# Recommendation model: embedding lookups, pairwise dots and a three-layer top network

A Trainium2 kernel in raw Bass, and a series of changes to it. Each change is traced through the code, then its result is given.

The kernel works through 16 tiles of 128 samples in four blocks. In each block some features are gathered by Pool's indirect DMA and turned by TensorE transposes in three rotating `short_bank` PSUM banks, while the others are looked up by multiplying one-hot matrices, made by DVE and ACT, with tables split into a high and a low part. `combined` holds all vectors of a tile; TensorE forms the pairwise dots in the same `short_bank` banks, ACT copies them to SBUF, and SP, joined by ACT for the last tile, stores and reloads them through DRAM as input of the three matrix layers. SP also streams ids, tables, dense columns and weights into a few reused places. Each engine runs its own fixed instruction list, and counting semaphores such as `half_done`, `table_high`, `look_moved` and `dots_copied` order the reuse of every place and bank.

## The inputs

The reference program's inputs, by name, type and shape:

~~~text
r_dense_features: float32 [2048, 128]
ids: int32 [2048, 26]
tbl_0: float32 [1250, 128]
tbl_1: float32 [1000, 128]
tbl_2: float32 [1250, 128]
tbl_3: float32 [12500, 128]
tbl_4: float32 [1250, 128]
tbl_5: float32 [1000, 128]
tbl_6: float32 [125000, 128]
tbl_7: float32 [1000, 128]
tbl_8: float32 [1250, 128]
tbl_9: float32 [1000, 128]
tbl_10: float32 [12500, 128]
tbl_11: float32 [1250, 128]
tbl_12: float32 [1250, 128]
tbl_13: float32 [1250, 128]
tbl_14: float32 [1250, 128]
tbl_15: float32 [1250, 128]
tbl_16: float32 [1250, 128]
tbl_17: float32 [1000, 128]
tbl_18: float32 [1250, 128]
tbl_19: float32 [1250, 128]
tbl_20: float32 [1000, 128]
tbl_21: float32 [1250, 128]
tbl_22: float32 [1000, 128]
tbl_23: float32 [12500, 128]
tbl_24: float32 [1000, 128]
tbl_25: float32 [1000, 128]
W_top1: float32 [607, 512]
b_top1: float32 [512]
W_top2: float32 [512, 256]
b_top2: float32 [256]
W_top3: float32 [256, 1]
~~~

## The kernel

This version passes the check below. Parts that the changes do not touch are left out, as marked.

~~~python
from contextlib import ExitStack
import numpy as np
import concourse.bass as bass
from concourse import mybir
F32, F32R, I32 = mybir.dt.float32, mybir.dt.float32r, mybir.dt.int32
ALU = mybir.AluOpType
RELU, ABS = mybir.ActivationFunctionType.Relu, mybir.ActivationFunctionType.Abs
P = 128
BATCH, D, FEATURES = 2048, 128, 26
TILES = BATCH // P
PER_BLOCK = 4
BLOCKS = TILES // PER_BLOCK
LAST = BLOCKS - 1
COLS = PER_BLOCK * P
PER_HALF = 2
HALF_COLS = PER_HALF * P
VECTORS = FEATURES + 1
REACH = (VECTORS - 1) // 2
PAIRS = VECTORS * REACH
H1, H2 = 512, 256
LAYER1, LAYER2 = H1 // P, H2 // P
TABLE_ROWS = [1250, 1000, 1250, 12500, 1250, 1000, 125000, 1000, 1250, 1000, 12500, 1250, 1250, 1250, 1250, 1250, 1250,
              1000, 1250, 1250, 1000, 1250, 1000, 12500, 1000, 1000]
SLOT_FEATURES = [6, 3, 10, 23, 2, 4, 8, 11, 12, 13, 14, 15, 16, 18, 19, 21, 1, 5, 7, 9, 17, 20, 0, 22, 24, 25]
SLOT_VECTORS = [0] + [f + 1 for f in SLOT_FEATURES]
GATHERED = [18, 14, 16, 16]
MOST_GATHERED = max(GATHERED)
IN_BLOCK = [FEATURES - n for n in GATHERED]
BLOCK_OF = [m for m in range(BLOCKS) for _ in range(IN_BLOCK[m])]
LOOKS = len(BLOCK_OF)
FIRST_LOOK = [sum(IN_BLOCK[:m]) for m in range(BLOCKS + 1)]
SLOT_ORDER = [list(reversed(range(8))), [4, 5, 6, 7, 0, 1, 2, 3, 8, 9, 10, 11], list(reversed(range(10))), list(range(10))]
LOOK_SLOT = [slot for order in SLOT_ORDER for slot in order]
LOOK_FEATURE = [SLOT_FEATURES[GATHERED[m] + LOOK_SLOT[s]] for s, m in enumerate(BLOCK_OF)]
ROWS_K = 125
ROWS_SPRAY = ROWS_K - ROWS_K % 16
CHUNKS = [TABLE_ROWS[f] // ROWS_K for f in LOOK_FEATURE]
TABLE_PLACES = 4
HOT_PLACES = 20
ID_PLACES = 6
LOOK_PLACES = 17
SPLIT_AHEAD = 2
AGAIN = [m > 0 and s - FIRST_LOOK[m] < TABLE_PLACES for s, m in enumerate(BLOCK_OF)]
TABLE_PLACE = []
for s, m in enumerate(BLOCK_OF):
    TABLE_PLACE.append(s if s < TABLE_PLACES else TABLE_PLACE[2 * FIRST_LOOK[m] - 1 - s if AGAIN[s] else s - TABLE_PLACES])
HIGH, LOW = range(2)
GROUPS = [[4, 4, 4, 3, 3], [4, 4, 3, 3], [4, 4, 4, 4], [4, 4, 4, 4]]
IN_QUAD = 4
QUADS = P // IN_QUAD
ROW_TILES = 2
AT_ONCE = 2
SQUARE = AT_ONCE * VECTORS
HALF_P = P // AT_ONCE
SPAN = P // IN_QUAD
LOADED = VECTORS + SPAN
PER_BANK = 8
FILLS = QUADS // PER_BANK
WRAPPED = VECTORS + REACH
F_PER_K = P // REACH
K_PAIRS = F_PER_K * REACH
K_TILES = 1 + PAIRS // K_PAIRS
PAIR_SLICES = K_TILES - 1
STORES = 2 * IN_QUAD
PAIR_LOADS = PAIR_SLICES * IN_QUAD
WEIGHT_LOADS = 7
SHORT_BANKS, LOOK_BANKS, OUT_BANKS = 3, 2, 2
ROW_COLS = {8: 0, 10: 16}
UNITS = [(m, 0, COLS) for m in range(LAST)] + [(LAST, 0, HALF_COLS), (LAST, HALF_COLS, HALF_COLS + P),
                                               (LAST, HALF_COLS + P, COLS)]
STORED = [(t, PER_HALF) for t in range(0, TILES - PER_HALF, PER_HALF)] + [(TILES - 2, 1), (TILES - 1, 1)]
OUTS = LAYER1 + LAYER2 + 1
FIRST, SECOND, THIRD = range(LAYER1), range(LAYER1, LAYER1 + LAYER2), LAYER1 + LAYER2
HALVES_AFTER = [[7, 6, 6, 5], [6, 5, 5, 4], [6, 5, 5, 4]]
OUTS_AFTER = [4, 6, 7, 7]
FIRST_MOVES = [6, 9, 8, 8]
PART_PAIRS = [(HIGH, HIGH), (HIGH, LOW), (LOW, HIGH)]
SPLIT_WEIGHTS = 2
SPLIT_BESIDE = 2
ACT_HOTS = [1, 2, 4, 5, 7]
LOOKS_BEFORE_TURN = 7
START_IDS_AHEAD = 5
DENSE_AFTER = 1
HIGH_PAIR = 6
def high_after(s):
    if s == HIGH_PAIR + 1:
        return []
    return [s + SPLIT_AHEAD, s + SPLIT_AHEAD + 1] if s == HIGH_PAIR else [s + SPLIT_AHEAD]
def group_slots(t, g):
    sizes = GROUPS[t // PER_BLOCK]
    first = sum(sizes[:g])
    return range(first, first + sizes[g])
def n_groups(t):
    return len(GROUPS[t // PER_BLOCK])
def groups_by(t):
    return sum(n_groups(i) for i in range(t + 1))
def evens_by(t):
    return sum((n_groups(i) + 1) // 2 for i in range(t + 1))
def odds_by(t):
    return sum(n_groups(i) // 2 for i in range(t + 1))
def turn_use(t, g):
    return groups_by(t - 1) + t * FILLS + g
def fill_use(t, b):
    return groups_by(t) + t * FILLS + b
def gathered_by(t, g):
    return sum(len(group_slots(i, g)) for i in range(t % ROW_TILES, t + 1, ROW_TILES) if g < n_groups(i))
def halves(s):
    c = CHUNKS[s]
    return [range(c // 2), range(c // 2, c)]
def splits_by(s):
    return AGAIN[:s + 1].count(False)
def loads_by(s):
    return sum(TABLE_PLACE[i] == TABLE_PLACE[s] and not AGAIN[i] for i in range(s + 1))
def look_place(s):
    m = BLOCK_OF[s]
    return (LOOK_PLACES - IN_BLOCK[m] if m % 2 == 0 else 0) + LOOK_SLOT[s]
def block_before(s):
    return next((BLOCK_OF[i] for i in reversed(range(FIRST_LOOK[BLOCK_OF[s]])) if look_place(i) == look_place(s)), None)
def chunks_before(s):
    return sum(CHUNKS[:s])
HALF_ENDS = [chunks_before(s) + part[-1] + 1 for s in range(LOOKS) for part in halves(s)]
def runs_of(s, h):
    part = halves(s)[h]
    place, n = (chunks_before(s) + part[0]) % HOT_PLACES, len(part)
    first = min(n, HOT_PLACES - place)
    return [run for run in ((part[0], first, place), (part[0] + first, n - first, 0)) if run[1]]
def by_act(half):
    s, h = divmod(half, 2)
    return h == 1 and s in ACT_HOTS
def hots_by_act(half):
    return sum(by_act(i) for i in range(half + 1))
def hots_by_dve(half):
    return half + 1 - hots_by_act(half)
def halves_beside(t, g):
    before = 2 * IN_BLOCK[0] + sum(HALVES_AFTER[i // PER_BLOCK][i % PER_BLOCK] for i in range(t - 1))
    beside = HALVES_AFTER[(t - 1) // PER_BLOCK][(t - 1) % PER_BLOCK]
    return before + 1 + (g - 1) * beside // (n_groups(t + ROW_TILES) - 2)
def free_places(half):
    if HALF_ENDS[half] <= HOT_PLACES:
        return 0
    last_read = HALF_ENDS[half] - 1 - HOT_PLACES
    return 1 + next(i for i, end in enumerate(HALF_ENDS) if last_read < end)
def look_steps(half):
    s, h = divmod(half, 2)
    part = list(halves(s)[h])
    return [("look", s, part[:2]), ("look", s, part[2:])]
def out_steps(v):
    return ([("product", v, i, k) for i in FIRST for k in range(K_TILES)]
            + [("product", v, i, k) for i in SECOND for k in range(LAYER1)] + [("third", v)])
def matmuls(step):
    return 2 * len(step[2]) if step[0] == "look" else 2
def merge(looks, outs, spread):
    at = [(spread * (i + 0.5) / len(looks), 0, i) for i in range(len(looks))]
    at += [((i + 0.5) / len(outs), 1, i) for i in range(len(outs))]
    return [(looks, outs)[which][i] for _, which, i in sorted(at)]
def work_after(t):
    m, u = divmod(t, PER_BLOCK)
    if m == LAST:
        half, one, two = out_steps(LAST), out_steps(LAST + 1), out_steps(LAST + 2)
        return [out_steps(LAST - 1)[:12], out_steps(LAST - 1)[12:-1], [],
                half[4:-1] + one[:2] + half[-1:] + one[2:-1] + two[:2] + one[-1:] + two[2:]][u]
    first = 2 * FIRST_LOOK[m + 1] + sum(HALVES_AFTER[m][:u])
    looks = [step for half in range(first, first + HALVES_AFTER[m][u]) for step in look_steps(half)]
    outs = out_steps(m - 1)[sum(OUTS_AFTER[:u]):sum(OUTS_AFTER[:u + 1])] if m > 0 else []
    if u == 0:
        return looks[:2 * SPLIT_BESIDE] + merge(looks[2 * SPLIT_BESIDE:], outs, 1.0)
    return merge(looks, outs, 0.8 if u == PER_BLOCK - 1 else 1.0)
def steps_after(t):
    ahead = [("turn", t + 1, g) for g in range(n_groups(t + 1))] if t + 1 < TILES else []
    m, u = divmod(t, PER_BLOCK)
    if m > 1 and u == 0:
        ahead = out_steps(m - 2)[-1:] + ahead
    if t == TILES - 2:
        ahead = ahead[:-1] + out_steps(LAST - 1)[-1:] + out_steps(LAST)[:4] + ahead[-1:]
    return ahead + work_after(t)
STEPS = [steps_after(t) for t in range(TILES)]
START = [step for half in range(2 * IN_BLOCK[0]) for step in look_steps(half)]
START[4 * LOOKS_BEFORE_TURN:4 * LOOKS_BEFORE_TURN] = [("turn", 0, g) for g in range(n_groups(0))]
def done_in(steps):
    ends = []
    for step in steps:
        if step[0] == "turn":
            ends.append(step)
        elif step[0] == "look" and step[2][-1] == CHUNKS[step[1]] - 1:
            ends.append(("look", step[1]))
        elif step[0] == "third":
            ends.append(("out", step[1], THIRD))
        elif step[0] == "product" and step[3] == (K_TILES if step[2] in FIRST else LAYER1) - 1:
            ends.append(("out", step[1], step[2]))
    return ends
ENDS = [done_in(steps) for steps in STEPS]
def looks_in(t):
    return [end[1] for end in ENDS[t] if end[0] == "look"]
def moves_by(t):
    return sum(len(move_parts(tile)) for tile in range(t + 1))
def move_parts(t):
    m, u = divmod(t, PER_BLOCK)
    return [(0, FIRST_MOVES[m]), (FIRST_MOVES[m], IN_BLOCK[m])] if u == 0 else [(0, IN_BLOCK[m])]
def out_number(v, i):
    return v * OUTS + i
def part_of(t):
    h = next(h for h, (first, tiles) in enumerate(STORED) if first <= t < first + tiles)
    return h, t - STORED[h][0]
def unit_parts(v):
    return [h for h, (first, _) in enumerate(STORED) if unit_of(first)[0] == v]
def unit_of(t):
    m, u = divmod(t, PER_BLOCK)
    v = next(v for v, (of, a, b) in enumerate(UNITS) if of == m and a <= u * P < b)
    return v, u - UNITS[v][1] // P
def unit_tiles(v):
    return (UNITS[v][2] - UNITS[v][1]) // P
def pair_rows():
    at = {}
    for a in range(VECTORS):
        for b in range(a + 1, VECTORS):
            at[a, b] = D + len(at)
    rows = []
    for f in range(VECTORS):
        for k in range(1, REACH + 1):
            pair = SLOT_VECTORS[f], SLOT_VECTORS[(f + k) % VECTORS]
            rows.append(at[min(pair), max(pair)])
    return rows
def build(nc, dense, ids, ids_by_feature, tables, W1, b1, W2, b2, W3, y):
    with ExitStack() as ctx:
        def sb(name, shape, dt=F32):
            return ctx.enter_context(nc.sbuf_tensor(name, shape, dt))
        def sem(name):
            return ctx.enter_context(nc.semaphore(name))
        def bank(name):
            return ctx.enter_context(nc.psum_tensor(name, [P, 512], F32))
# ... lines 231 to 234 left out
        for i in range(TABLE_PLACES):
            shape = [P, max(CHUNKS[s] for s in range(LOOKS) if TABLE_PLACE[s] == i), D]
            with nc.sbuf_tensor(f"whole_table{i}", shape, F32) as whole:
# ... lines 238 to 251 left out
        with nc.sbuf_tensor("dense_cols", [P, 2, COLS], F32) as dense_cols:
# ... lines 253 to 255 left out
        with nc.sbuf_tensor("pairs", [P, PAIR_SLICES, COLS], F32) as pairs:
# ... lines 257 to 259 left out
        with nc.sbuf_tensor("w1_again", [P, H1], F32) as w1_again:
# ... lines 261 to 263 left out
        with nc.sbuf_tensor("w1", [P, K_TILES, H1], F32) as w1:
# ... lines 265 to 274 left out
        block_scratch = [nc.dram_tensor(f"block_scratch{i}", (P, WRAPPED, PER_HALF * QUADS), F32).ap() for i in range(2)]
        last_scratch = [nc.dram_tensor(f"last_scratch{i}", (P, WRAPPED, STORED[2 * LAST + i][1] * QUADS), F32).ap()
# ... lines 277 to 319 left out
        def fill_bank(t, b):
            return short_bank[fill_use(t, b) % SHORT_BANKS]
        def turn_bank(t, g):
            return short_bank[turn_use(t, g) % SHORT_BANKS]
        def bank_row(c):
            return row_bank[:, ROW_COLS[c]:ROW_COLS[c] + c]
        def group_views(t, g):
            slots = group_slots(t, g)
            return (combined[:, :, 1 + slots[0]:2 + slots[-1]],
                    turn_bank(t, g)[:, 0:len(slots) * P].rearrange("d (s p) -> d p s", s=len(slots)))
        def landed(t, g):
            return gathered[t % ROW_TILES][g], 16 * gathered_by(t, g)
        def part_stored(h):
            if h < 2 * LAST:
                return scratch_stored[h % 2], STORES * 16 * (h // 2 + 1)
            return scratch_stored[2 + h - 2 * LAST], STORES * 16
        def loaded(v):
            return pairs_loaded[max(0, v - LAST + 1)], PAIR_LOADS * len(unit_parts(v)) * 16 * (v + 1 if v < LAST else 1)
        def copied(n):
            return (out_copied, n + 1) if n < LAST * OUTS else (late_copied, n + 1 - LAST * OUTS)
        def dots_of(h):
            first, tiles = STORED[h]
            at = first % PER_HALF * SQUARE * QUADS
            return all_dots[:, at:at + SQUARE * tiles * QUADS].rearrange("p (c q) -> p c q", c=SQUARE)
        def weight_parts(w):
            return w[:, 0, :], w[0:K_PAIRS, 1:K_TILES, :]
        def input_views(m):
            return [(dense_cols[:, m % 2, :], high_dense[:], low_dense[:, m % 2, :]),
                    (pairs[0:K_PAIRS], high_pairs[0:K_PAIRS], low_pairs[0:K_PAIRS])]
        def scratch_of(h):
            return block_scratch[h % 2] if h < 2 * LAST else last_scratch[h - 2 * LAST]
        def store_dots(h, j):
            to, of = scratch_of(h)[j * SPAN:(j + 1) * SPAN], dots_of(h)
            row, c = j // AT_ONCE * HALF_P + j % AT_ONCE * VECTORS, j % AT_ONCE * VECTORS
            return [(to[:, 1:VECTORS, :], of[row:row + SPAN, c + 1:c + VECTORS, :]),
                    (to[:, VECTORS:WRAPPED, :], of[row:row + SPAN, c:c + REACH, :])]
        def load_pairs(v, h, k, j):
            first, tiles = STORED[h]
            u = first - UNITS[v][0] * PER_BLOCK - UNITS[v][1] // P
            to = pairs[0:K_PAIRS, k, UNITS[v][1]:UNITS[v][2]].rearrange("p (j q) -> p j q", j=IN_QUAD)
            step = WRAPPED + 1
            at = step * F_PER_K * k + 1
            of = scratch_of(h)[j * SPAN:(j + 1) * SPAN].rearrange("f g q -> (f g) q")[at:at + step * F_PER_K]
            of = of.rearrange("(f k) q -> f k q", k=step)[:, 0:REACH]
            return to[:, j, u * QUADS:(u + tiles) * QUADS], of
        def bias_and_place(v, i):
            m, a, b = UNITS[v]
            of = out_bank[out_number(v, i) % OUT_BANKS]
            if i in FIRST:
                return bias1[:, i:i + 1], hidden1[:, i, a:b], of[:, 0:b - a]
            o = i - LAYER1
            return (bias2[:, o:o + 1],
                    hidden2[:, o, a // P:b // P, :].rearrange("h u (i j) -> h j u i", j=IN_QUAD),
                    of[:, 0:b - a].rearrange("h (j u i) -> h j u i", j=IN_QUAD, u=unit_tiles(v)))
        def result_and_place(v):
            m, a, b = UNITS[v]
            return (y_sb[:, m * PER_BLOCK + a // P:m * PER_BLOCK + b // P],
                    out_bank[out_number(v, THIRD) % OUT_BANKS][:, a // P:b // P])
        @block.sync
        def _(sp):
            def load_dense(m):
                if m > 1:
                    sp.wait_ge(out_done, out_number(m - 2, LAYER1))
                    sp.wait_ge(dense_copied, (m - 1) * PER_BLOCK)
                sp.dma_start(dense_cols[:, m % 2, :], dense[:, m * COLS:(m + 1) * COLS]).then_inc(dense_loaded[m % 2], 16)
            def load_ids(s):
                i = s % ID_PLACES
                sp.dma_start(spread_ids[:, i, :], ids_by_feature[s:s + 1, :].to_broadcast([P, COLS])).then_inc(
                    spread_loaded[i], 16)
            def load_table(s):
                i = TABLE_PLACE[s]
                t = tables[LOOK_FEATURE[s]].rearrange("(p c) d -> p c d", c=CHUNKS[s])
                for a, b in ((0, ROWS_SPRAY), (ROWS_SPRAY, ROWS_K)):
                    sp.dma_start(whole_table[i][a:b, 0:CHUNKS[s], :], t[a:b]).then_inc(table_loaded[i], 16)
            def load_ids_in_place_of(s):
                sp.wait_ge(one_hot_ready, hots_by_dve(2 * s + 1))
                if by_act(2 * s + 1):
                    sp.wait_ge(act_hot_ready, hots_by_act(2 * s + 1))
                load_ids(s + ID_PLACES)
            def load_next_table(s):
                if s + TABLE_PLACES < LOOKS and not AGAIN[s + TABLE_PLACES]:
                    sp.wait_ge(half_done, 2 * (s + 1))
                    load_table(s + TABLE_PLACES)
            def load_ahead(s):
                if s + ID_PLACES < LOOKS:
                    load_ids_in_place_of(s)
                load_next_table(s)
            def load_weights():
                sp.dma_start(w1[:, 0, :], W1[0:D, :]).then_inc(weights_loaded, 16)
                sp.dma_start(w1_again[:], W1[D + PAIRS:D + PAIRS + D, :]).then_inc(weights_loaded, 16)
                sp.dma_start(w1[0:K_PAIRS, 1:K_TILES, :],
                             W1[D:D + PAIRS, :].rearrange("(k p) n -> p k n", p=K_PAIRS)).then_inc(weights_loaded, 16)
                sp.dma_start(w2[:], W2.rearrange("(k p) n -> p k n", p=P)).then_inc(weights_loaded, 16)
                with nc.allow_non_contiguous_dma(reason="a few hundred words of biases, once"):
                    sp.dma_start(w3[:], W3.rearrange("(k p) o -> p (k o)", p=P)).then_inc(weights_loaded, 16)
                    sp.dma_start(bias1[:], b1.rearrange("(k p) -> p k", p=P)).then_inc(weights_loaded, 16)
                    sp.dma_start(bias2[:], b2.rearrange("(k p) -> p k", p=P)).then_inc(weights_loaded, 16)
            def store_part(h, samples):
                sp.wait_ge(dots_copied, sum(STORED[h]) * FILLS)
                if h > 1 and h % 2 == 0 and h < 2 * LAST:
                    sp.wait_ge(*loaded(h // 2 - 1))
                for j in samples:
                    for to, of in store_dots(h, j):
                        sp.dma_start(to, of).then_inc(part_stored(h)[0], 16)
            def load_part(h, samples):
                v = unit_of(STORED[h][0])[0]
                sp.wait_ge(*part_stored(h))
                if v > 0:
                    sp.wait_ge(out_done, out_number(UNITS[v][0] - 1, LAYER1))
                for j in samples:
                    for k in range(PAIR_SLICES):
                        to, of = load_pairs(v, h, k, j)
                        sp.dma_start(to, of).then_inc(loaded(v)[0], 16)
            sp.dma_start(all_ids[:], ids_by_tile).then_inc(ids_loaded, 16)
            for s in range(TABLE_PLACES):
                load_ids(s)
                load_table(s)
            for s in range(TABLE_PLACES, START_IDS_AHEAD):
                load_ids(s)
            for s in range(IN_BLOCK[0]):
                load_next_table(s)
                if s + START_IDS_AHEAD < ID_PLACES:
                    load_ids(s + START_IDS_AHEAD)
                else:
                    load_ids_in_place_of(s + START_IDS_AHEAD - ID_PLACES)
                if s == DENSE_AFTER:
                    load_dense(0)
            for s in range(IN_BLOCK[0] + START_IDS_AHEAD - ID_PLACES, IN_BLOCK[0]):
                load_ids_in_place_of(s)
            load_dense(1)
            for t in range(TILES):
                m, u = divmod(t, PER_BLOCK)
                looks = looks_in(t)
                last = t == TILES - 1
                ends = [h for h, part in enumerate(STORED) if t + 1 == sum(part)]
                for h in ends:
                    store_part(h, range(IN_QUAD // 2) if last else range(IN_QUAD))
                for h in ends:
                    if h % 2 == 1 or h >= 2 * LAST:
                        load_part(h, range(IN_QUAD // 2) if last else range(IN_QUAD))
                for s in looks:
                    load_ahead(s)
                if u == PER_BLOCK - 2 and m < LAST:
                    load_part(2 * m, range(IN_QUAD))
                if t == 0:
                    load_weights()
                if u == PER_BLOCK - 2 and m > 0 and m + 1 < BLOCKS:
                    load_dense(m + 1)
            sp.wait_ge(*copied(LAST * OUTS - 1))
            sp.wait_ge(*copied(len(UNITS) * OUTS - 1))
            sp.dma_start(y.rearrange("(p t) o -> p (t o)", t=TILES), y_sb[:]).then_inc(y_stored, 16)
            sp.wait_ge(y_stored, 16)
        @block.gpsimd
        def _(pool):
            def gather(t, groups):
                for g in groups:
                    for slot in group_slots(t, g):
                        nc.gpsimd.indirect_dma_start(
                            rows[:, t % ROW_TILES, slot, :], None, tables[SLOT_FEATURES[slot]][:, :],
                            bass.IndirectOffsetOnAxis(ap=all_ids[:, t, slot:slot + 1], axis=0)).then_inc(gathered[t % ROW_TILES][g], 16)
            nc.gpsimd.memset(ones[:], 1.0).then_inc(ones_ready, 1)
            nc.gpsimd.memset(identity[:], 0.0).then_inc(identity_cleared, 1)
# ... lines 482 to 488 left out
            pool.wait_ge(ids_loaded, 16)
            for t in range(ROW_TILES):
                gather(t, range(n_groups(t)))
            for t in range(TILES - ROW_TILES):
                pool.wait_ge(turned_done, groups_by(t))
                gather(t + ROW_TILES, range(1))
                for g in range(1, n_groups(t + ROW_TILES) - 1):
                    if 0 < t <= LAST * PER_BLOCK:
                        pool.wait_ge(half_done, halves_beside(t, g))
                    gather(t + ROW_TILES, range(g, g + 1))
                pool.wait_ge(dots_done, (t + 1) * FILLS - 1)
                gather(t + ROW_TILES, range(n_groups(t + ROW_TILES) - 1, n_groups(t + ROW_TILES)))
        @block.tensor
        def _(pe):
            def look_up(s, chunks):
# ... lines 504 to 509 left out
                if by_act(2 * s + h):
                    pe.wait_ge(act_hot_ready, hots_by_act(2 * s + h))
                else:
                    pe.wait_ge(one_hot_ready, hots_by_dve(2 * s + h))
                for c in chunks:
                    for part in (HIGH, LOW):
# ... lines 516 to 520 left out
            def out_use(v, i):
                return out_bank[out_number(v, i) % OUT_BANKS]
            def wait_for_bank(v, i):
                if out_number(v, i) >= OUT_BANKS:
                    pe.wait_ge(*copied(out_number(v, i) - OUT_BANKS))
# ... lines 526 to 556 left out
            def third(v):
                m, a, b = UNITS[v]
                wait_for_bank(v, THIRD)
                pe.wait_ge(*copied(out_number(v, THIRD) - 1))
                for u in range(a // P, b // P):
                    for k in range(LAYER2):
                        last = nc.tensor.matmul(out_use(v, THIRD)[:, u:u + 1], hidden2[:, k, u, :], w3[:, k:k + 1],
                                                start=(k == 0), stop=(k == LAYER2 - 1))
                last.then_inc(out_done, 1)
            def wait_for_use(n):
                before = n - SHORT_BANKS
                if before < 0:
                    return
                t = next(t for t in range(TILES) if before < fill_use(t, FILLS))
                if before >= fill_use(t, 0):
                    pe.wait_ge(dots_copied, t * FILLS + before - fill_use(t, 0) + 1)
                elif (before - turn_use(t, 0)) % 2 == 0:
                    pe.wait_ge(even_copied, evens_by(t - 1) + (before - turn_use(t, 0)) // 2 + 1)
                else:
                    pe.wait_ge(odd_copied, odds_by(t - 1) + (before - turn_use(t, 0)) // 2 + 1)
            def turn_group(t, g):
                wait_for_use(turn_use(t, g))
                if t == 0 and g == 0:
                    pe.wait_ge(constants_ready, 2 + len(chunk_row))
                pe.wait_ge(*landed(t, g))
                for q, slot in enumerate(group_slots(t, g)):
                    last = nc.tensor.transpose(turn_bank(t, g)[:, q * P:(q + 1) * P], rows[:, t % ROW_TILES, slot, :], identity[:])
                last.then_inc(turned_done, 1)
            def dot_tile(t):
                pe.wait_ge(even_copied, evens_by(t))
                pe.wait_ge(odd_copied, odds_by(t))
                pe.wait_ge(dense_copied, t + 1)
                pe.wait_ge(look_moved, moves_by(t))
                for b in range(FILLS):
                    wait_for_use(fill_use(t, b))
# ... lines 592 to 599 left out
            def work(steps):
                for kind, *of in steps:
                    if kind == "look":
                        look_up(*of)
                    elif kind == "product":
                        product(*of)
                    elif kind == "third":
                        third(*of)
                    else:
                        turn_group(*of)
            work(START)
# ... lines 611 to 614 left out
        def _(act):
            def high_part(s):
                if s >= LOOKS or AGAIN[s]:
                    return
                i, c = TABLE_PLACE[s], CHUNKS[s]
                if s >= TABLE_PLACES:
                    act.wait_ge(half_done, 2 * (s - TABLE_PLACES + 1))
                act.wait_ge(table_loaded[i], loads_by(s) * 32)
                nc.scalar.copy(high_table[i][0:ROWS_K, 0:c, :], whole_table[i][0:ROWS_K, 0:c, :]).then_inc(table_high, 1)
            def make_half(half):
                s, h = divmod(half, 2)
                act.wait_ge(spread_loaded[s % ID_PLACES], (s // ID_PLACES + 1) * 16)
                if free_places(half):
                    act.wait_ge(half_done, free_places(half))
                for c in halves(s)[h]:
                    row = chunk_row[CHUNKS[s]][:, c:c + 1]
                    last = nc.scalar.activation(one_hot[:, (chunks_before(s) + c) % HOT_PLACES, :],
                                                spread_ids[:, s % ID_PLACES, :], ABS, bias=row, scale=-1.0)
                last.then_inc(act_distances, 1)
                act.wait_ge(act_distances, hots_by_act(half))
                for c, n, place in runs_of(s, h):
                    hots = one_hot[:, place:place + n, :]
                    last = nc.scalar.activation(hots, hots, RELU, bias=ones[:, 0:1], scale=-1.0)
                last.then_inc(act_hot_ready, 1)
            def copy_look(s):
                if block_before(s) is not None:
                    act.wait_ge(look_moved, moves_by(block_before(s) * PER_BLOCK + PER_BLOCK - 1))
                act.wait_ge(half_done, 2 * (s + 1))
                nc.scalar.copy(looked_up[:, look_place(s), :], look_bank[s % LOOK_BANKS][:]).then_inc(look_copied, 1)
            def wait_for_tile(t):
                if t > 0:
                    act.wait_ge(dots_done, t * FILLS)
            def move_looks(t, first, last):
                m, u = divmod(t, PER_BLOCK)
                for a, b in move_parts(t):
                    if u == 0 and not first <= a < last:
                        continue
                    s = min(range(FIRST_LOOK[m] + a, FIRST_LOOK[m] + b), key=look_place)
                    slot, place = LOOK_SLOT[s], look_place(s)
                    act.wait_ge(look_copied, FIRST_LOOK[m] + b)
                    wait_for_tile(t)
                    nc.scalar.copy(combined[:, :, 1 + GATHERED[m] + slot:1 + GATHERED[m] + slot + b - a],
                                   looked_up[:, place:place + b - a, u * P:(u + 1) * P].rearrange("d n p -> d p n")).then_inc(
                                       look_moved, 1)
            def copy_dense(t):
                m, u = divmod(t, PER_BLOCK)
                v, place = unit_of(t)
                _, a, b = UNITS[v]
                act.wait_ge(dense_loaded[m % 2], (m // 2 + 1) * 16)
                wait_for_tile(t)
                nc.scalar.copy(
                    combined[:, :, 0].rearrange("d (i j) -> d j i", j=IN_QUAD),
                    dense_cols[:, m % 2, a:b].rearrange("d (j u i) -> d u j i", j=IN_QUAD, u=unit_tiles(v))[:, place]).then_inc(
                        dense_copied, 1)
            def copy_group(t, g):
                act.wait_ge(turned_done, groups_by(t - 1) + g + 1)
                wait_for_tile(t)
                to, of = group_views(t, g)
                nc.scalar.copy(to, of).then_inc(odd_copied, 1)
            def copy_dots(t, b):
                h, place = part_of(t)
                if h > 0 and place == 0 and b == 0:
                    act.wait_ge(*part_stored(min(h - 1, 2 * LAST)))
                act.wait_ge(dots_done, t * FILLS + b + 1)
                at = place * QUADS + b * PER_BANK
                nc.scalar.copy(dots_of(h)[:, :, at:at + PER_BANK],
                               fill_bank(t, b)[:, 0:PER_BANK * SQUARE].rearrange("p (q c) -> p c q", q=PER_BANK)).then_inc(
                                   dots_copied, 1)
            def copy_out(v, i):
                if (v, i) == (0, 0):
                    act.wait_ge(weights_loaded, WEIGHT_LOADS * 16)
                act.wait_ge(out_done, out_number(v, i) + 1)
                if i == THIRD:
                    to, of = result_and_place(v)
                    nc.scalar.copy(to, of).then_inc(out_copied, 1)
                else:
                    bias, to, of = bias_and_place(v, i)
                    nc.scalar.activation(to, of, RELU, bias=bias).then_inc(out_copied, 1)
            def high_weights():
                act.wait_ge(weights_folded, 1)
                for to, of in zip(weight_parts(high_w1), weight_parts(w1)):
                    last = nc.scalar.copy(to, of)
                last.then_inc(weights_high, 1)
            def high_inputs(m):
                act.wait_ge(*loaded(m))
                for whole, high, _ in input_views(m):
                    last = nc.scalar.copy(high, whole)
                last.then_inc(inputs_high, 1)
            def copy_ends(ends):
                for kind, *of in ends:
                    if kind == "turn":
                        t, g = of
                        if g == 0 and t > PER_BLOCK and t % PER_BLOCK == 1:
                            high_inputs(t // PER_BLOCK - 1)
                        if g == 0 and t > 0:
                            move_looks(t, 0, FIRST_MOVES[t // PER_BLOCK])
                        if g % 2 == 1:
                            copy_group(t, g)
                    elif kind == "look":
                        s, = of
                        copy_look(s)
                        m = BLOCK_OF[s]
                        for ahead in high_after(s):
                            high_part(ahead)
                        if s == FIRST_MOVES[0] - 1:
                            move_looks(0, 0, FIRST_MOVES[0])
                        if s == FIRST_LOOK[m + 1] - 1:
                            move_looks(m * PER_BLOCK, FIRST_MOVES[m], IN_BLOCK[m])
                        if s + SPLIT_AHEAD in ACT_HOTS[1:]:
                            make_half(2 * (s + SPLIT_AHEAD) + 1)
                    elif of[0] < LAST:
                        copy_out(*of)
            act.wait_ge(ones_ready, 1)
            nc.scalar.activation(first_use[:], ones[:], ABS)
            high_part(0)
            act.wait_ge(constants_ready, 2 + len(chunk_row))
            high_part(1)
            make_half(2 * ACT_HOTS[0] + 1)
            start = done_in(START)
            copy_ends(start[:LOOKS_BEFORE_TURN])
            copy_dense(0)
            copy_ends(start[LOOKS_BEFORE_TURN:])
            for t in range(TILES):
                for b in range(FILLS):
                    copy_dots(t, b)
                if t + 1 < TILES:
                    copy_dense(t + 1)
                    copy_ends(ENDS[t])
                if t == SPLIT_WEIGHTS:
                    high_weights()
            v, h = len(UNITS) - 1, len(STORED) - 1
            act.wait_ge(dots_copied, TILES * FILLS)
            for j in range(IN_QUAD // 2, IN_QUAD):
                for to, of in store_dots(h, j):
                    nc.scalar.dma_start(to, of).then_inc(part_stored(h)[0], 16)
            act.wait_ge(*part_stored(h))
            act.wait_ge(out_done, out_number(LAST - 1, LAYER1))
            for j in range(IN_QUAD // 2, IN_QUAD):
                for k in range(PAIR_SLICES):
# ... lines 754 to 756 left out
        def _(dve):
            def split_table(s):
                i, c = TABLE_PLACE[s], CHUNKS[s]
                dve.wait_ge(table_high, splits_by(s))
                nc.vector.tensor_tensor(low_table[i][0:ROWS_K, 0:c, :], whole_table[i][0:ROWS_K, 0:c, :],
                                        high_table[i][0:ROWS_K, 0:c, :], ALU.subtract).then_inc(table_split, 1)
            def make_half(half):
                s, h = divmod(half, 2)
                if h == 0:
                    dve.wait_ge(spread_loaded[s % ID_PLACES], (s // ID_PLACES + 1) * 16)
                if free_places(half):
                    dve.wait_ge(half_done, free_places(half))
                for c, n, place in runs_of(s, h):
                    last = nc.vector.tensor_tensor(
                        one_hot[:, place:place + n, :], spread_ids[:, s % ID_PLACES:s % ID_PLACES + 1, :].to_broadcast([P, n, COLS]),
                        bank_row(CHUNKS[s])[:, c:c + n].unsqueeze(2).to_broadcast([P, n, COLS]), ALU.is_equal)
                last.then_inc(one_hot_ready, 1)
                if not AGAIN[s] and (h == 0 if s < FIRST_LOOK[1] else h == 1 or by_act(half + 1)):
                    split_table(s)
            def copy_group(t, g):
                dve.wait_ge(turned_done, groups_by(t - 1) + g + 1)
                if t > 0:
                    dve.wait_ge(dots_done, t * FILLS)
                to, of = group_views(t, g)
                nc.vector.tensor_copy(to, of).then_inc(even_copied, 1)
            def copy_out(v, i):
                dve.wait_ge(out_done, out_number(v, i) + 1)
                if i == THIRD:
                    to, of = result_and_place(v)
                    nc.vector.tensor_copy(to, of).then_inc(late_copied, 1)
                else:
                    bias, to, of = bias_and_place(v, i)
                    nc.vector.tensor_scalar(to, of, bias, 0.0, ALU.add, ALU.max).then_inc(late_copied, 1)
            def fold_weights():
                dve.wait_ge(weights_loaded, WEIGHT_LOADS * 16)
                nc.vector.tensor_tensor(w1[:, 0, :], w1[:, 0, :], w1_again[:], ALU.add).then_inc(weights_folded, 1)
            def low_weights():
                dve.wait_ge(weights_high, 1)
                for to, of, high in zip(weight_parts(low_w1), weight_parts(w1), weight_parts(high_w1)):
                    last = nc.vector.tensor_tensor(to, of, high, ALU.subtract)
                last.then_inc(weights_split, 1)
            def whole_weights():
                dve.wait_ge(out_done, out_number(LAST - 1, LAYER1))
                for to, low, high in zip(weight_parts(w1), weight_parts(low_w1), weight_parts(high_w1)):
                    last = nc.vector.tensor_tensor(to, high, low, ALU.add)
                last.then_inc(weights_whole, 1)
            def low_inputs(m):
                dve.wait_ge(inputs_high, m + 1)
                for whole, high, low in input_views(m):
                    last = nc.vector.tensor_tensor(low, whole, high, ALU.subtract)
                last.then_inc(inputs_split, 1)
            def make(made, count):
                for half in range(made, min(made + count, 2 * LOOKS)):
                    if not by_act(half):
                        make_half(half)
                return min(made + count, 2 * LOOKS)
# ... lines 813 to 841 left out
_INS = (['r_dense_features', 'ids'] + [f'tbl_{i}' for i in range(FEATURES)]
        + ['W_top1', 'b_top1', 'W_top2', 'b_top2', 'W_top3'])
def kernel(**inputs):
# ... lines 845 to 849 left out
    for name in _INS:
# ... lines 851 to 864 left out
        args[name] = nc.dram_tensor("in_" + name, a.shape, mybir.dt.from_np(a.dtype), kind="ExternalInput").ap()
# ... lines 866 to 868 left out
    by_feature = nc.dram_tensor("in_ids_by_feature", a.shape, mybir.dt.from_np(a.dtype), kind="ExternalInput").ap()
    y = nc.dram_tensor("out_y", (BATCH, 1), F32, kind="ExternalOutput").ap()
# ... lines 871 to 874 left out
~~~

## The check

Each version is built for the chip and then run in the instruction-level simulator with its race detector on. The run must end, and the outputs must be finite and agree with the reference within bounds. A version can fail by a data race (a PSUM bank conflict among them), a semaphore race, a deadlock, NaN or inf, wrong values, a read of memory that it has not written, or a refusal by the build. The simulator fills memory that was never written with NaN and refuses most reads of bytes that still belong to an earlier tile.

## Change 1, to the kernel above

~~~diff
--- before.py
+++ after.py
@@ -23,29 +23,28 @@
               1000, 1250, 1250, 1000, 1250, 1000, 12500, 1000, 1000]
 SLOT_FEATURES = [6, 3, 10, 23, 2, 4, 8, 11, 12, 13, 14, 15, 16, 18, 19, 21, 1, 5, 7, 9, 17, 20, 0, 22, 24, 25]
 SLOT_VECTORS = [0] + [f + 1 for f in SLOT_FEATURES]
-GATHERED = [18, 14, 16, 16]
+GATHERED = [13, 13, 13, 13]
 MOST_GATHERED = max(GATHERED)
 IN_BLOCK = [FEATURES - n for n in GATHERED]
 BLOCK_OF = [m for m in range(BLOCKS) for _ in range(IN_BLOCK[m])]
 LOOKS = len(BLOCK_OF)
 FIRST_LOOK = [sum(IN_BLOCK[:m]) for m in range(BLOCKS + 1)]
-SLOT_ORDER = [list(reversed(range(8))), [4, 5, 6, 7, 0, 1, 2, 3, 8, 9, 10, 11], list(reversed(range(10))), list(range(10))]
-LOOK_SLOT = [slot for order in SLOT_ORDER for slot in order]
+LOOK_SLOT = [s - FIRST_LOOK[m] if m % 2 == 0 else FIRST_LOOK[m + 1] - 1 - s for s, m in enumerate(BLOCK_OF)]
 LOOK_FEATURE = [SLOT_FEATURES[GATHERED[m] + LOOK_SLOT[s]] for s, m in enumerate(BLOCK_OF)]
 ROWS_K = 125
 ROWS_SPRAY = ROWS_K - ROWS_K % 16
 CHUNKS = [TABLE_ROWS[f] // ROWS_K for f in LOOK_FEATURE]
 TABLE_PLACES = 4
 HOT_PLACES = 20
-ID_PLACES = 6
-LOOK_PLACES = 17
+ID_PLACES = 5
+LOOK_PLACES = 20
 SPLIT_AHEAD = 2
 AGAIN = [m > 0 and s - FIRST_LOOK[m] < TABLE_PLACES for s, m in enumerate(BLOCK_OF)]
 TABLE_PLACE = []
 for s, m in enumerate(BLOCK_OF):
     TABLE_PLACE.append(s if s < TABLE_PLACES else TABLE_PLACE[2 * FIRST_LOOK[m] - 1 - s if AGAIN[s] else s - TABLE_PLACES])
 HIGH, LOW = range(2)
-GROUPS = [[4, 4, 4, 3, 3], [4, 4, 3, 3], [4, 4, 4, 4], [4, 4, 4, 4]]
+GROUPS = [[4, 3, 3, 3] for _ in range(BLOCKS)]
 IN_QUAD = 4
 QUADS = P // IN_QUAD
 ROW_TILES = 2
@@ -71,17 +70,17 @@
 STORED = [(t, PER_HALF) for t in range(0, TILES - PER_HALF, PER_HALF)] + [(TILES - 2, 1), (TILES - 1, 1)]
 OUTS = LAYER1 + LAYER2 + 1
 FIRST, SECOND, THIRD = range(LAYER1), range(LAYER1, LAYER1 + LAYER2), LAYER1 + LAYER2
-HALVES_AFTER = [[7, 6, 6, 5], [6, 5, 5, 4], [6, 5, 5, 4]]
+HALVES_AFTER = [[8, 7, 6, 5] for _ in range(LAST)]
 OUTS_AFTER = [4, 6, 7, 7]
-FIRST_MOVES = [6, 9, 8, 8]
+FIRST_MOVES = [10, 10, 10, 10]
 PART_PAIRS = [(HIGH, HIGH), (HIGH, LOW), (LOW, HIGH)]
 SPLIT_WEIGHTS = 2
 SPLIT_BESIDE = 2
-ACT_HOTS = [1, 2, 4, 5, 7]
-LOOKS_BEFORE_TURN = 7
+ACT_HOTS = [1, 2, 4, 5, 7, 8, 10, 11]
+LOOKS_BEFORE_TURN = 9
 START_IDS_AHEAD = 5
 DENSE_AFTER = 1
-HIGH_PAIR = 6
+HIGH_PAIR = 9
 def high_after(s):
     if s == HIGH_PAIR + 1:
         return []
@@ -112,8 +111,7 @@
 def loads_by(s):
     return sum(TABLE_PLACE[i] == TABLE_PLACE[s] and not AGAIN[i] for i in range(s + 1))
 def look_place(s):
-    m = BLOCK_OF[s]
-    return (LOOK_PLACES - IN_BLOCK[m] if m % 2 == 0 else 0) + LOOK_SLOT[s]
+    return BLOCK_OF[s] % 2 * (LOOK_PLACES - IN_BLOCK[0]) + LOOK_SLOT[s]
 def block_before(s):
     return next((BLOCK_OF[i] for i in reversed(range(FIRST_LOOK[BLOCK_OF[s]])) if look_place(i) == look_place(s)), None)
 def chunks_before(s):
@@ -133,8 +131,7 @@
     return half + 1 - hots_by_act(half)
 def halves_beside(t, g):
     before = 2 * IN_BLOCK[0] + sum(HALVES_AFTER[i // PER_BLOCK][i % PER_BLOCK] for i in range(t - 1))
-    beside = HALVES_AFTER[(t - 1) // PER_BLOCK][(t - 1) % PER_BLOCK]
-    return before + 1 + (g - 1) * beside // (n_groups(t + ROW_TILES) - 2)
+    return before + 1 + (g - 1) * HALVES_AFTER[(t - 1) // PER_BLOCK][(t - 1) % PER_BLOCK] // 2
 def free_places(half):
     if HALF_ENDS[half] <= HOT_PLACES:
         return 0
@@ -649,7 +646,7 @@
                 for a, b in move_parts(t):
                     if u == 0 and not first <= a < last:
                         continue
-                    s = min(range(FIRST_LOOK[m] + a, FIRST_LOOK[m] + b), key=look_place)
+                    s = FIRST_LOOK[m] + (a if m % 2 == 0 else b - 1)
                     slot, place = LOOK_SLOT[s], look_place(s)
                     act.wait_ge(look_copied, FIRST_LOOK[m] + b)
                     wait_for_tile(t)
~~~

This change gathers thirteen features per block and looks up the other thirteen, resizing the places, groups, moves and start-up schedule to match. Two things are to be checked: whether each `looked_up` place is read by its last `move_looks` before `copy_look` reuses it, and whether ACT can issue every `high_part` that DVE's `split_table` awaits before DVE's tile 0 `copy_group` without needing a later look.

`copy_look` waits on `look_moved` through `block_before(s)`. Even blocks use places 0–12 and odd blocks 7–19, so look 20 is the first to meet a used place, 12, and waits for 5 moves. It ends in `ENDS[2]`, behind `("turn", 3, 0)`, where ACT issues tile 3's move. That wait is met. `copy_ends(start[:LOOKS_BEFORE_TURN])` covers looks 0–8 and issues `high_part` through 10. These need `half_done` 14, given by looks 0–6 ahead of the turn.

The banks decide. Tile 0's groups of 4, 3, 3, 3 take uses 0–3. `fill_use(0, 0)` is 4, bank 1, where only use 1 came before: three transposes, columns 0–383. `copy_dots(0, 0)` reads `[:, 0:PER_BANK * SQUARE]`, 432 columns on 128 partitions.

The dots' matmuls are left out, but `LOADED` = 59 of each `HALF_P` = 64 gives rows 0–58 and 64–122, the ones that `store_dots` takes. Rows 59–63 and 123–127 hold only what transposes left, so columns 384–431 there are read unwritten. On a chip no store takes those rows, and stale data would do no harm.

Verdict: it reads memory that it has not written, or goes out of bounds.

Result: the version read memory that it had not written, or went out of bounds.

~~~text
RuntimeError: Attempt to read data for psum tensor short_bank1 (id: 2) accessed memory that's partially uninitialized
~~~

## Change 2, to the kernel above

~~~diff
--- before.py
+++ after.py
@@ -23,14 +23,13 @@
               1000, 1250, 1250, 1000, 1250, 1000, 12500, 1000, 1000]
 SLOT_FEATURES = [6, 3, 10, 23, 2, 4, 8, 11, 12, 13, 14, 15, 16, 18, 19, 21, 1, 5, 7, 9, 17, 20, 0, 22, 24, 25]
 SLOT_VECTORS = [0] + [f + 1 for f in SLOT_FEATURES]
-GATHERED = [18, 14, 16, 16]
+GATHERED = [14, 14, 14, 14]
 MOST_GATHERED = max(GATHERED)
 IN_BLOCK = [FEATURES - n for n in GATHERED]
 BLOCK_OF = [m for m in range(BLOCKS) for _ in range(IN_BLOCK[m])]
 LOOKS = len(BLOCK_OF)
 FIRST_LOOK = [sum(IN_BLOCK[:m]) for m in range(BLOCKS + 1)]
-SLOT_ORDER = [list(reversed(range(8))), [4, 5, 6, 7, 0, 1, 2, 3, 8, 9, 10, 11], list(reversed(range(10))), list(range(10))]
-LOOK_SLOT = [slot for order in SLOT_ORDER for slot in order]
+LOOK_SLOT = [s - FIRST_LOOK[m] if m % 2 == 0 else FIRST_LOOK[m + 1] - 1 - s for s, m in enumerate(BLOCK_OF)]
 LOOK_FEATURE = [SLOT_FEATURES[GATHERED[m] + LOOK_SLOT[s]] for s, m in enumerate(BLOCK_OF)]
 ROWS_K = 125
 ROWS_SPRAY = ROWS_K - ROWS_K % 16
@@ -38,14 +37,14 @@
 TABLE_PLACES = 4
 HOT_PLACES = 20
 ID_PLACES = 6
-LOOK_PLACES = 17
+LOOK_PLACES = 18
 SPLIT_AHEAD = 2
 AGAIN = [m > 0 and s - FIRST_LOOK[m] < TABLE_PLACES for s, m in enumerate(BLOCK_OF)]
 TABLE_PLACE = []
 for s, m in enumerate(BLOCK_OF):
     TABLE_PLACE.append(s if s < TABLE_PLACES else TABLE_PLACE[2 * FIRST_LOOK[m] - 1 - s if AGAIN[s] else s - TABLE_PLACES])
 HIGH, LOW = range(2)
-GROUPS = [[4, 4, 4, 3, 3], [4, 4, 3, 3], [4, 4, 4, 4], [4, 4, 4, 4]]
+GROUPS = [[4, 4, 3, 3] for _ in range(BLOCKS)]
 IN_QUAD = 4
 QUADS = P // IN_QUAD
 ROW_TILES = 2
@@ -71,17 +70,17 @@
 STORED = [(t, PER_HALF) for t in range(0, TILES - PER_HALF, PER_HALF)] + [(TILES - 2, 1), (TILES - 1, 1)]
 OUTS = LAYER1 + LAYER2 + 1
 FIRST, SECOND, THIRD = range(LAYER1), range(LAYER1, LAYER1 + LAYER2), LAYER1 + LAYER2
-HALVES_AFTER = [[7, 6, 6, 5], [6, 5, 5, 4], [6, 5, 5, 4]]
+HALVES_AFTER = [[7, 6, 6, 5] for _ in range(LAST)]
 OUTS_AFTER = [4, 6, 7, 7]
-FIRST_MOVES = [6, 9, 8, 8]
+FIRST_MOVES = [9, 9, 9, 9]
 PART_PAIRS = [(HIGH, HIGH), (HIGH, LOW), (LOW, HIGH)]
 SPLIT_WEIGHTS = 2
 SPLIT_BESIDE = 2
-ACT_HOTS = [1, 2, 4, 5, 7]
-LOOKS_BEFORE_TURN = 7
+ACT_HOTS = [1, 2, 4, 5, 7, 8, 10]
+LOOKS_BEFORE_TURN = 9
 START_IDS_AHEAD = 5
 DENSE_AFTER = 1
-HIGH_PAIR = 6
+HIGH_PAIR = 8
 def high_after(s):
     if s == HIGH_PAIR + 1:
         return []
@@ -112,8 +111,7 @@
 def loads_by(s):
     return sum(TABLE_PLACE[i] == TABLE_PLACE[s] and not AGAIN[i] for i in range(s + 1))
 def look_place(s):
-    m = BLOCK_OF[s]
-    return (LOOK_PLACES - IN_BLOCK[m] if m % 2 == 0 else 0) + LOOK_SLOT[s]
+    return BLOCK_OF[s] % 2 * (LOOK_PLACES - IN_BLOCK[0]) + LOOK_SLOT[s]
 def block_before(s):
     return next((BLOCK_OF[i] for i in reversed(range(FIRST_LOOK[BLOCK_OF[s]])) if look_place(i) == look_place(s)), None)
 def chunks_before(s):
@@ -133,8 +131,7 @@
     return half + 1 - hots_by_act(half)
 def halves_beside(t, g):
     before = 2 * IN_BLOCK[0] + sum(HALVES_AFTER[i // PER_BLOCK][i % PER_BLOCK] for i in range(t - 1))
-    beside = HALVES_AFTER[(t - 1) // PER_BLOCK][(t - 1) % PER_BLOCK]
-    return before + 1 + (g - 1) * beside // (n_groups(t + ROW_TILES) - 2)
+    return before + 1 + (g - 1) * HALVES_AFTER[(t - 1) // PER_BLOCK][(t - 1) % PER_BLOCK] // 2
 def free_places(half):
     if HALF_ENDS[half] <= HOT_PLACES:
         return 0
@@ -649,7 +646,7 @@
                 for a, b in move_parts(t):
                     if u == 0 and not first <= a < last:
                         continue
-                    s = min(range(FIRST_LOOK[m] + a, FIRST_LOOK[m] + b), key=look_place)
+                    s = FIRST_LOOK[m] + (a if m % 2 == 0 else b - 1)
                     slot, place = LOOK_SLOT[s], look_place(s)
                     act.wait_ge(look_copied, FIRST_LOOK[m] + b)
                     wait_for_tile(t)
~~~

This change gathers fourteen features in every block, looks up the other twelve, and adjusts `LOOK_PLACES`, the groups, the moves and the start-up constants. Two things are to be checked: whether ACT issues each `high_part` that `split_table` needs around tile 0's turn without waiting on a look behind that turn, and whether `look_place` and `move_looks` agree on contiguous places in forward and reversed blocks.

`START` puts the turn behind step 36, after looks 0–8. On ACT, looks 0–7 issue `high_part` 2–9, and look 8, being `HIGH_PAIR`, issues 10 and 11. The last needs `half_done` 16, looks 0–7. All twelve increments that `splits_by(11)` counts thus precede `copy_dense(0)` and need no look behind the turn.

In even blocks the place equals the slot, and `move_looks` starts at look `a`. In odd blocks the slot falls as s rises, and look `b - 1` has the lowest slot, 12 − b; both sides of the copy run over b − a consecutive indices. The two agree.

The fault is in the banks. Tile 0's groups 4, 4, 3, 3 write banks 0, 1, 2, 0. Fill 0 is use 4, bank 1, with all 512 columns written. Fill 1 is use 5, bank 2, where use 2 wrote columns 0–383. `copy_dots(0, 1)` reads 432 columns of 128 partitions, while the dots' rows in `store_dots` are 0–58 and 64–122. Rows 59–63 and 123–127 of columns 384–431 are read unwritten. A chip would copy stale words that no store takes.

Verdict: it reads memory that it has not written, or goes out of bounds.

Result: the version read memory that it had not written, or went out of bounds.

~~~text
RuntimeError: Attempt to read data for psum tensor short_bank2 (id: 3) accessed memory that's partially uninitialized
~~~

## Change 3, to the kernel above

~~~diff
--- before.py
+++ after.py
@@ -21,31 +21,30 @@
 LAYER1, LAYER2 = H1 // P, H2 // P
 TABLE_ROWS = [1250, 1000, 1250, 12500, 1250, 1000, 125000, 1000, 1250, 1000, 12500, 1250, 1250, 1250, 1250, 1250, 1250,
               1000, 1250, 1250, 1000, 1250, 1000, 12500, 1000, 1000]
-SLOT_FEATURES = [6, 3, 10, 23, 2, 4, 8, 11, 12, 13, 14, 15, 16, 18, 19, 21, 1, 5, 7, 9, 17, 20, 0, 22, 24, 25]
+SLOT_FEATURES = [6, 3, 10, 23, 2, 4, 8, 11, 12, 13, 14, 15, 16, 18, 1, 5, 7, 19, 9, 17, 20, 21, 22, 24, 25, 0]
 SLOT_VECTORS = [0] + [f + 1 for f in SLOT_FEATURES]
-GATHERED = [18, 14, 16, 16]
+GATHERED = [14, 14, 14, 14]
 MOST_GATHERED = max(GATHERED)
 IN_BLOCK = [FEATURES - n for n in GATHERED]
 BLOCK_OF = [m for m in range(BLOCKS) for _ in range(IN_BLOCK[m])]
 LOOKS = len(BLOCK_OF)
 FIRST_LOOK = [sum(IN_BLOCK[:m]) for m in range(BLOCKS + 1)]
-SLOT_ORDER = [list(reversed(range(8))), [4, 5, 6, 7, 0, 1, 2, 3, 8, 9, 10, 11], list(reversed(range(10))), list(range(10))]
-LOOK_SLOT = [slot for order in SLOT_ORDER for slot in order]
+LOOK_SLOT = [s - FIRST_LOOK[m] if m % 2 == 0 else FIRST_LOOK[m + 1] - 1 - s for s, m in enumerate(BLOCK_OF)]
 LOOK_FEATURE = [SLOT_FEATURES[GATHERED[m] + LOOK_SLOT[s]] for s, m in enumerate(BLOCK_OF)]
 ROWS_K = 125
 ROWS_SPRAY = ROWS_K - ROWS_K % 16
 CHUNKS = [TABLE_ROWS[f] // ROWS_K for f in LOOK_FEATURE]
 TABLE_PLACES = 4
 HOT_PLACES = 20
-ID_PLACES = 6
-LOOK_PLACES = 17
-SPLIT_AHEAD = 2
+ID_PLACES = 7
+LOOK_PLACES = 18
+HOTS_AHEAD = 2
 AGAIN = [m > 0 and s - FIRST_LOOK[m] < TABLE_PLACES for s, m in enumerate(BLOCK_OF)]
 TABLE_PLACE = []
 for s, m in enumerate(BLOCK_OF):
     TABLE_PLACE.append(s if s < TABLE_PLACES else TABLE_PLACE[2 * FIRST_LOOK[m] - 1 - s if AGAIN[s] else s - TABLE_PLACES])
 HIGH, LOW = range(2)
-GROUPS = [[4, 4, 4, 3, 3], [4, 4, 3, 3], [4, 4, 4, 4], [4, 4, 4, 4]]
+GROUPS = [[4, 4, 4, 2]] + [[4, 4, 3, 3] for _ in range(LAST)]
 IN_QUAD = 4
 QUADS = P // IN_QUAD
 ROW_TILES = 2
@@ -71,21 +70,17 @@
 STORED = [(t, PER_HALF) for t in range(0, TILES - PER_HALF, PER_HALF)] + [(TILES - 2, 1), (TILES - 1, 1)]
 OUTS = LAYER1 + LAYER2 + 1
 FIRST, SECOND, THIRD = range(LAYER1), range(LAYER1, LAYER1 + LAYER2), LAYER1 + LAYER2
-HALVES_AFTER = [[7, 6, 6, 5], [6, 5, 5, 4], [6, 5, 5, 4]]
+HALVES_AFTER = [[7, 6, 6, 5] for _ in range(LAST)]
 OUTS_AFTER = [4, 6, 7, 7]
-FIRST_MOVES = [6, 9, 8, 8]
+FIRST_MOVES = [9, 9, 9, 9]
 PART_PAIRS = [(HIGH, HIGH), (HIGH, LOW), (LOW, HIGH)]
 SPLIT_WEIGHTS = 2
 SPLIT_BESIDE = 2
-ACT_HOTS = [1, 2, 4, 5, 7]
-LOOKS_BEFORE_TURN = 7
+ACT_HOTS = [1, 2, 4, 5, 7, 8, 10]
+LOOKS_BEFORE_TURN = 9
 START_IDS_AHEAD = 5
 DENSE_AFTER = 1
-HIGH_PAIR = 6
-def high_after(s):
-    if s == HIGH_PAIR + 1:
-        return []
-    return [s + SPLIT_AHEAD, s + SPLIT_AHEAD + 1] if s == HIGH_PAIR else [s + SPLIT_AHEAD]
+HIGH_AHEAD = 3
 def group_slots(t, g):
     sizes = GROUPS[t // PER_BLOCK]
     first = sum(sizes[:g])
@@ -112,8 +107,7 @@
 def loads_by(s):
     return sum(TABLE_PLACE[i] == TABLE_PLACE[s] and not AGAIN[i] for i in range(s + 1))
 def look_place(s):
-    m = BLOCK_OF[s]
-    return (LOOK_PLACES - IN_BLOCK[m] if m % 2 == 0 else 0) + LOOK_SLOT[s]
+    return BLOCK_OF[s] % 2 * (LOOK_PLACES - IN_BLOCK[0]) + LOOK_SLOT[s]
 def block_before(s):
     return next((BLOCK_OF[i] for i in reversed(range(FIRST_LOOK[BLOCK_OF[s]])) if look_place(i) == look_place(s)), None)
 def chunks_before(s):
@@ -133,8 +127,7 @@
     return half + 1 - hots_by_act(half)
 def halves_beside(t, g):
     before = 2 * IN_BLOCK[0] + sum(HALVES_AFTER[i // PER_BLOCK][i % PER_BLOCK] for i in range(t - 1))
-    beside = HALVES_AFTER[(t - 1) // PER_BLOCK][(t - 1) % PER_BLOCK]
-    return before + 1 + (g - 1) * beside // (n_groups(t + ROW_TILES) - 2)
+    return before + 1 + (g - 1) * HALVES_AFTER[(t - 1) // PER_BLOCK][(t - 1) % PER_BLOCK] // 2
 def free_places(half):
     if HALF_ENDS[half] <= HOT_PLACES:
         return 0
@@ -637,8 +630,8 @@
                     last = nc.scalar.activation(hots, hots, RELU, bias=ones[:, 0:1], scale=-1.0)
                 last.then_inc(act_hot_ready, 1)
             def copy_look(s):
-                if block_before(s) is not None:
-                    act.wait_ge(look_moved, moves_by(block_before(s) * PER_BLOCK + PER_BLOCK - 1))
+                if s >= LOOK_PLACES:
+                    act.wait_ge(look_moved, moves_by(BLOCK_OF[s - LOOK_PLACES] * PER_BLOCK + PER_BLOCK - 1))
                 act.wait_ge(half_done, 2 * (s + 1))
                 nc.scalar.copy(looked_up[:, look_place(s), :], look_bank[s % LOOK_BANKS][:]).then_inc(look_copied, 1)
             def wait_for_tile(t):
@@ -649,7 +642,7 @@
                 for a, b in move_parts(t):
                     if u == 0 and not first <= a < last:
                         continue
-                    s = min(range(FIRST_LOOK[m] + a, FIRST_LOOK[m] + b), key=look_place)
+                    s = FIRST_LOOK[m] + (a if m % 2 == 0 else b - 1)
                     slot, place = LOOK_SLOT[s], look_place(s)
                     act.wait_ge(look_copied, FIRST_LOOK[m] + b)
                     wait_for_tile(t)
@@ -714,14 +707,13 @@
                         s, = of
                         copy_look(s)
                         m = BLOCK_OF[s]
-                        for ahead in high_after(s):
-                            high_part(ahead)
+                        high_part(s + HIGH_AHEAD)
                         if s == FIRST_MOVES[0] - 1:
                             move_looks(0, 0, FIRST_MOVES[0])
                         if s == FIRST_LOOK[m + 1] - 1:
                             move_looks(m * PER_BLOCK, FIRST_MOVES[m], IN_BLOCK[m])
-                        if s + SPLIT_AHEAD in ACT_HOTS[1:]:
-                            make_half(2 * (s + SPLIT_AHEAD) + 1)
+                        if s + HOTS_AHEAD in ACT_HOTS[1:]:
+                            make_half(2 * (s + HOTS_AHEAD) + 1)
                     elif of[0] < LAST:
                         copy_out(*of)
             act.wait_ge(ones_ready, 1)
@@ -730,6 +722,7 @@
             act.wait_ge(constants_ready, 2 + len(chunk_row))
             high_part(1)
             make_half(2 * ACT_HOTS[0] + 1)
+            high_part(2)
             start = done_in(START)
             copy_ends(start[:LOOKS_BEFORE_TURN])
             copy_dense(0)
~~~

This change reorders `SLOT_FEATURES`, gathers fourteen features per block, uses seven id places, and runs `high_part` three looks ahead. Two things are to be checked: whether `high_part(s + HIGH_AHEAD)` waits only on a table load and a look that can finish before it, and whether the `s - LOOK_PLACES` wait in `copy_look` names the block that last used that `looked_up` place.

ACT issues `high_part` 0, 1 and 2 on tables that SP loads without a wait, then `high_part(s + HIGH_AHEAD)` right after `copy_look(s)`. From table 4 on it waits for `half_done` 2s, below the 2s + 2 that `copy_look(s)` has already met. The table comes from `load_next_table(s - 1)`, which waits for the same 2s; at start-up SP's id waits ahead of it are on one-hots of look s − 4 and older. Looks 0–8 so bring `table_high` to 12, all of block 0, before `copy_dense(0)`. Tables 12–15 are `AGAIN` and return.

Blocks 0 and 2 use places 0–11 upward, blocks 1 and 3 places 17–6 downward. Looks 12–17 land on 17–12, never held. Looks 18–29 reuse places of block 0, and `s - LOOK_PLACES` is 0–11, block 0. Looks 30–41 reuse block 1, named by 12–23. Looks 42–47 reuse block 2, named by 24–29. Looks 18, 30 and 42 end in `ENDS[2]`, `ENDS[6]` and `ENDS[10]`, each behind the turn where ACT issues the awaited block's final move. Tile 0's first three groups of four write all 512 columns of the three banks, so no `copy_dots` reads an unwritten word.

Verdict: it passes the check.

Result: the version passed the check.
